# A change to a kernel

A Trainium2 kernel in raw Bass. Each change is traced through the code before it is run; then its result is given, and at the end why.

## The reference

~~~python
import numpy as np
import jax
import jax.numpy as jnp
def _softmax(x, axis=-1):
    return jax.nn.softmax(x, axis=axis)
def _gelu(x):
    return jax.nn.gelu(x, approximate=True)
def _silu(x):
    return jax.nn.silu(x)
def _sigmoid(x):
    return jax.nn.sigmoid(x)
def _layernorm(x, axis=-1, eps=1e-05):
    m = jnp.mean(x, axis=axis, keepdims=True)
    v = jnp.var(x, axis=axis, keepdims=True)
    return (x - m) / jnp.sqrt(v + eps)
def _scatter_add(tgt, idx, src, axis=0):
    return tgt.at[idx].add(src)
def _segment_sum(src, seg, n):
    return jax.ops.segment_sum(src, seg, n)
kernel_name = 'mk_prb_d1_jaxref_r8_d2275f'
def setup_inputs(seed: int=0):
    np.random.seed(seed)
    _w = jnp.asarray
    def _L0_attn_setup():
        import jax, jax.numpy as jnp
        import numpy as np
        B, S, E, H = (2, 256, 128, 8)
        DH = E // H
        F = DH // 2
        key = jax.random.key(seed)
        ks = jax.random.split(key, 7)
        sc = E ** (-0.5)
        return {'x': jax.random.normal(ks[0], (B, S, E), dtype=jnp.float32), 'Wq': jax.random.normal(ks[1], (E, E), dtype=jnp.float32) * sc, 'Wk': jax.random.normal(ks[2], (E, E), dtype=jnp.float32) * sc, 'Wv': jax.random.normal(ks[3], (E, E), dtype=jnp.float32) * sc, 'norm_w': jnp.ones((H, DH), dtype=jnp.float32), 'Wo': jax.random.normal(ks[4], (E, E), dtype=jnp.float32) * sc, 'bo': jnp.zeros((E,), dtype=jnp.float32), 'diff_weight': jnp.float32(0.2)}
    _L0_attn_in = _L0_attn_setup()
    def _L0_ffn_setup():
        import jax, jax.numpy as jnp
        import numpy as np
        D_MODEL, FF_DIM = (128, 256)
        N_SHARED, N_ROUTED, TOP_K = (1, 8, 2)
        BATCH, SEQ = (2, 256)
        key = jax.random.key(seed)
        ks = jax.random.split(key, 8)
        init = lambda k, shape: jax.random.normal(k, shape, jnp.float32) * 0.02
        x = jax.random.normal(ks[0], (BATCH, SEQ, D_MODEL), jnp.float32)
        Wg = init(ks[1], (D_MODEL, N_ROUTED))
        Ws1 = init(ks[2], (D_MODEL, FF_DIM))
        Ws3 = init(ks[3], (D_MODEL, FF_DIM))
        Ws2 = init(ks[4], (FF_DIM, D_MODEL))
        We1 = init(ks[5], (N_ROUTED, D_MODEL, FF_DIM))
        We3 = init(ks[6], (N_ROUTED, D_MODEL, FF_DIM))
        We2 = init(ks[7], (N_ROUTED, FF_DIM, D_MODEL))
        return {'x': x, 'Wg': Wg, 'Ws1': Ws1, 'Ws3': Ws3, 'Ws2': Ws2, 'We1': We1, 'We3': We3, 'We2': We2}
    _L0_ffn_in = _L0_ffn_setup()
    _d = {'L0_attn_x': _L0_attn_in['x'], 'L0_attn_Wq': _L0_attn_in['Wq'], 'L0_attn_Wk': _L0_attn_in['Wk'], 'L0_attn_Wv': _L0_attn_in['Wv'], 'L0_attn_norm_w': _L0_attn_in['norm_w'], 'L0_attn_Wo': _L0_attn_in['Wo'], 'L0_attn_bo': _L0_attn_in['bo'], 'L0_attn_diff_weight': _L0_attn_in['diff_weight'], 'L0_ffn_Wg': _L0_ffn_in['Wg'], 'L0_ffn_Ws1': _L0_ffn_in['Ws1'], 'L0_ffn_Ws3': _L0_ffn_in['Ws3'], 'L0_ffn_Ws2': _L0_ffn_in['Ws2'], 'L0_ffn_We1': _L0_ffn_in['We1'], 'L0_ffn_We3': _L0_ffn_in['We3'], 'L0_ffn_We2': _L0_ffn_in['We2']}
    _x0 = _d['L0_attn_x']
    _d['L0_attn_x'] = jax.random.normal(jax.random.fold_in(jax.random.key(seed), 1), (8, 512, 128), dtype=_x0.dtype)
    del _x0
    return _d
def reference(L0_attn_x, L0_attn_Wq, L0_attn_Wk, L0_attn_Wv, L0_attn_norm_w, L0_attn_Wo, L0_attn_bo, L0_attn_diff_weight, L0_ffn_Wg, L0_ffn_Ws1, L0_ffn_Ws3, L0_ffn_Ws2, L0_ffn_We1, L0_ffn_We3, L0_ffn_We2):
    def _L0_attn_ref(x, Wq, Wk, Wv, norm_w, Wo, bo, diff_weight):
        import jax, jax.numpy as jnp
        import numpy as np
        B, S, E, H = (2, 256, 128, 8)
        DH = E // H
        F = DH // 2
        b, s, e = x.shape
        qs = (x @ Wq.T).reshape(b, s, H, 2, F)
        ks_ = (x @ Wk.T).reshape(b, s, H, 2, F)
        vs = (x @ Wv.T).reshape(b, s, H, DH)
        scale = F ** (-0.5)
        scores = jnp.einsum('bqhif,bkhif->ibhqk', qs, ks_) * scale
        atts = jax.nn.softmax(scores, axis=-1)
        att = atts[0] - diff_weight * atts[1]
        o = jnp.einsum('bhqk,bkhe->bqhe', att, vs)
        eps = jnp.finfo(o.dtype).eps
        rms = jax.lax.rsqrt(jnp.mean(o * o, axis=(-2, -1), keepdims=True) + eps)
        normed = (o * rms * norm_w).reshape(b, s, e)
        return (normed @ Wo.T + bo) * (1.0 - diff_weight)
    def _L0_ffn_ref(x, Wg, Ws1, Ws3, Ws2, We1, We3, We2):
        import jax, jax.numpy as jnp
        import numpy as np
        D_MODEL, FF_DIM = (128, 256)
        N_SHARED, N_ROUTED, TOP_K = (1, 8, 2)
        BATCH, SEQ = (2, 256)
        B, S, d = x.shape
        E = Wg.shape[1]
        xf = x.reshape(-1, d)
        T = xf.shape[0]
        gates = jax.nn.sigmoid(xf @ Wg)
        vals, idx = jax.lax.top_k(gates, TOP_K)
        vals = vals / vals.sum(axis=-1, keepdims=True)
        w = jnp.zeros((T, E), x.dtype).at[jnp.arange(T)[:, None], idx].add(vals)
        shared = jax.nn.silu(xf @ Ws1) * (xf @ Ws3) @ Ws2
        h = jax.nn.silu(jnp.einsum('td,edf->tef', xf, We1)) * jnp.einsum('td,edf->tef', xf, We3)
        routed = jnp.einsum('tef,efd,te->td', h, We2, w)
        out = (shared + routed) / (N_SHARED + TOP_K)
        return out.reshape(B, S, d)
    x = L0_attn_x
    xn = _layernorm(x, axis=-1)
    x = x + _L0_attn_ref(xn, L0_attn_Wq, L0_attn_Wk, L0_attn_Wv, L0_attn_norm_w, L0_attn_Wo, L0_attn_bo, L0_attn_diff_weight) + _L0_ffn_ref(xn, L0_ffn_Wg, L0_ffn_Ws1, L0_ffn_Ws3, L0_ffn_Ws2, L0_ffn_We1, L0_ffn_We3, L0_ffn_We2)
    return x
_drawn_inputs = setup_inputs
def setup_inputs(seed=0):
    import zlib
    import numpy as np
    out = dict(_drawn_inputs(seed))
    spreads = {'L0_attn_norm_w': (1.0, 0.2), 'L0_attn_bo': (0.0, 0.1)}
    factors = {'L0_ffn_Wg': 8.0,
     'L0_ffn_Ws1': 8.0,
     'L0_ffn_Ws3': 8.0,
     'L0_ffn_Ws2': 8.0,
     'L0_ffn_We1': 8.0,
     'L0_ffn_We3': 8.0,
     'L0_ffn_We2': 8.0}
    for name, (base, spread) in spreads.items():
        noise = np.random.default_rng([zlib.crc32(name.encode()), seed]).standard_normal(out[name].shape)
        drawn = base * np.exp(spread * noise) if base else spread * noise
        out[name] = jnp.asarray(drawn.astype(out[name].dtype))
    for name, factor in factors.items():
        out[name] = (out[name] * factor).astype(out[name].dtype)
    return out
~~~

## The kernel

This version passes the check below. Parts that the changes do not touch are left out, as marked.

~~~python
import concourse.bass as bass
from concourse import mybir
from contextlib import ExitStack
def differential_attention_moe_block(
    nc: bass.Bass,
    x_in: bass.AP,
    Wq: bass.AP,
    Wk: bass.AP,
    Wv: bass.AP,
    norm_w: bass.AP,
    Wo: bass.AP,
    bo: bass.AP,
# ... lines 13 to 21 left out
):
# ... lines 23 to 27 left out
    AX = mybir.AxisListType.X
    BATCH, SEQ, D = x_in.shape
    H, DH = norm_w.shape
    MAPS = 2
    FD = DH // MAPS
    HM = H * MAPS
    E = We1.shape[0]
    FF = We1.shape[2]
# ... lines 36 to 44 stand in the diff
    GROUPS = HM // 4
    TILES = HM * QT
    UNITS = HM * QT // 2
    VW = 32
    NP = 8
    NHB = 4
    FC = FF // P
    CH = (E + SHARED) * FC
    RCH = E * FC
# ... lines 54 to 66 stand in the diff
        def sb(name, shape, dt=f32):
            return ctx.enter_context(nc.sbuf_tensor(name, shape, dt))
        def pb(name, shape):
            return ctx.enter_context(nc.psum_tensor(name, shape, f32))
        def sem(name):
            return ctx.enter_context(nc.semaphore(name))
        ident = sb("ident", [P, P])
        ident_b = sb("ident_b", [P, P], bf16)
        wqkvT = sb("wqkvT", [P, 3, P])
# ... lines 76 to 87 left out
        w2l = sb("w2l", [P, E + SHARED, FC, D], f32r)
        half = sb("half", [P, QT])
        one = sb("one", [P, 1])
        scrap = sb("scrap", [P, 1])
        rank = sb("rank", [P, QT, E])
        xin = sb("xin", [P, QT, D])
        xc = sb("xc", [P, QT, D])
        sq = sb("sq", [P, QT, D])
        xn = xc
        ln_s = sb("ln_s", [P, 5, QT])
# ... lines 98 to 116 stand in the diff
        o_st = sb("o_st", [P, 2, QT])
        nT = oT[:, GROUPS - 1, :]
        zg = sb("zg", [P, QT, E])
        eg = sb("eg", [P, QT, E])
# ... lines 121 to 133 stand in the diff
        w2 = probs[:, 0:-(-w2n // SEQ), :].rearrange("p a s -> p (a s)")[:, 0:w2n]\
            .rearrange("p (e c d) -> p e c d", c=FC, d=D)
        yT = nT
        res = sb("res", [P, QT, D])
        w_raw = res
        S = [pb(f"S{i}", [P, 2, SEQ]) for i in range(2)]
        ST = [pb(f"ST{i}", [P, SEQ]) for i in range(3)]
        O = pb("O", [P, SEQ])
        def score_banks(more):
# ... lines 143 to 156 stand in the diff
        s_ml = sem("m_loaded")
        s_st, s_p, s_av, s_oe = sem("st_ready"), sem("probs_ready"), sem("av_done"), sem("o_copied")
        s_ot, s_on, s_nT, s_nc = sem("oT_ready"), sem("o_steps"), sem("nT_ready"), sem("nT_copied")
        s_h1, s_h3, s_si, s_hm, s_hw = sem("h1_ready"), sem("h3_ready"), sem("silu_ready"), sem("hid_ready"), sem("hidw_ready")
        s_y, s_yc, s_u = sem("down_done"), sem("y_copied"), sem("u_ready")
        s_rs, s_rp = sem("ln_pow"), sem("rms_pow")
        s_rank, s_warm, s_ones = sem("rank_set"), sem("table_warm"), sem("ones_set")
        s_hh, s_hl = sem("hh_ready"), sem("hl_ready")
        s_xr, s_out, s_ost = sem("xres_loaded"), sem("res_ready"), sem("out_stored")
        block = ctx.enter_context(nc.Block())
        def batches(eng, attend, ffn):
            attend(0, 0, more=True, behind=False)
            with eng.Fori(0, BATCH // 2 - 1) as i:
                for par in range(2):
                    ffn(2 * i + par, par, more=True, prep=True)
                    attend(2 * i + par + 1, 1 - par, more=True, behind=True)
# ... lines 173 to 190 stand in the diff
            for j, w in enumerate((Wq, Wk, Wv, Wo)):
                sp.dma_start(w_raw[:, j, :], w).then_inc(s_wraw, 16)
            sp.dma_start(nw_col[:, :], norm_w.rearrange("h (e o) -> (h e) o", o=1)).then_inc(s_small, 16)
            sp.dma_start(bo_col[:, :], bo.rearrange("(d o) -> d o", o=1)).then_inc(s_small, 16)
            sp.dma_start(dw_col[:, :], diff_weight.partition_broadcast(P)).then_inc(s_small, 16)
            sp.dma_start(wg[:, :], Wg).then_inc(s_small, 16)
            sp.dma_start(w2[:, E, :, :], Ws2.rearrange("(c f) d -> f c d", f=P)).then_inc(s_wbig, 16)
            for c in range(FC):
                sp.dma_start(w2[:, 0:E, c, :], We2[:, c * P:(c + 1) * P, :].rearrange("e f d -> f e d"))\
                  .then_inc(s_wbig, 16)
# ... lines 201 to 216 stand in the diff
            def load_rw(x, par):
                sp.wait_ge(s_rws, 16 * x + 16)
                sp.wait_ge(s_hw, RCH * x)
                for e in range(NRW):
                    sp.dma_start(rwb[:, e, :], w_scr[par, e * SEQ:(e + 1) * SEQ].partition_broadcast(P))\
                      .then_inc(s_rwb[e], 16)
# ... lines 223 to 238 stand in the diff
                sp.wait_ge(s_out, b + 1)
                sp.dma_start(out[b].rearrange("(t p) d -> p t d", p=P), res[:, :, :]).then_inc(s_ost, 16)
            def attend(b, par, more, behind):
                if behind:
                    store_out(b - 1)
                    sp.wait_ge(s_ost, 16 * b)
                    load_res(b)
            def ffn(b, par, more, prep):
                if prep:
# ... lines 248 to 251 left out
                if prep:
                    sp.wait_ge(s_st, TILES * (b + 1))
# ... lines 254 to 256 left out
            batches(sp, attend, ffn)
            store_out(BATCH - 1)
            sp.wait_ge(s_ost, 16 * BATCH)
        @block.gpsimd
        def _(gp):
            nc.gpsimd.memset(half[:, :], -0.5).then_inc(s_half, 1)
            nc.gpsimd.memset(one[:, :], 1.0).then_inc(s_half, 1)
            nc.gpsimd.memset(ident[:, :], 0.0).then_inc(s_id, 1)
            nc.gpsimd.memset(ident_b[:, :], 0.0).then_inc(s_id, 1)
            gp.wait_ge(s_id, 2)
# ... lines 267 to 286 stand in the diff
                gp.wait_ge(s_xs, 2 * x + 1)
                nc.gpsimd.tensor_tensor(xl[par][:, :], xT[:, :], xh[par][:, :].bitcast(f32), ALU.subtract)\
                  .then_inc(s_xs, 1)
            def load_w13(e):
                for side, (ws, we) in enumerate(((Ws1, We1), (Ws3, We3))):
                    gp.dma_start(w13[:, e % NWB, side * FF:(side + 1) * FF], we[e] if e < E else ws)\
                      .then_inc(s_w13l[e % NWB], 16)
            gp.wait_ge(s_half, 2)
            ones = one[:, :].to_broadcast([P, SEQ])
            def norm_pow(x):
                gp.wait_ge(s_ln, LN_STEPS * x + 6)
                nc.gpsimd.tensor_tensor(ln_s[:, 4, :], ln_s[:, 3, :], half[:, :], ALU.pow).then_inc(s_rs, 1)
            def rms_pow(b):
                gp.wait_ge(s_on, OE_STEPS * b + 4 * QT + 3)
                nc.gpsimd.tensor_tensor(o_st[:, 0, :], o_st[:, 1, :], half[:, :], ALU.pow).then_inc(s_rp, 1)
            for i in range(2):
                nc.gpsimd.memset(vop[i][:, :, :, :], 0.0).then_inc(s_v0, 1)
# ... lines 304 to 322 stand in the diff
              .then_inc(s_w2s, 1)
            gp.wait_ge(s_w2s, 1)
            nc.gpsimd.tensor_copy(w2h[:, :, :, :], w2).then_inc(s_w2s, 1)
            gp.wait_ge(s_w2s, 2)
            nc.gpsimd.tensor_tensor(w2l[:, :, :, :], w2, w2h[:, :, :, :].bitcast(f32), ALU.subtract)\
              .then_inc(s_w2s, 1)
            for e in range(E + SHARED):
                gp.wait_ge(s_w13l[e % NWB], 32 * (e // NWB + 1))
                nc.gpsimd.tensor_copy(w13h[:, e, :], w13[:, e % NWB, :]).then_inc(s_w13, 1)
                gp.wait_ge(s_w13, 2 * e + 1)
                nc.gpsimd.tensor_tensor(w13l[:, e, :], w13[:, e % NWB, :], w13h[:, e, :].bitcast(f32), ALU.subtract)\
                  .then_inc(s_w13, 1)
                if e + NWB < E + SHARED:
                    gp.wait_ge(s_w13, 2 * e + 2)
# ... lines 337 to 339 left out
            def ffn(b, par, more, prep):
                for c in range(CH):
                    if prep and c == 3:
                        norm_pow(b + 2)
                    if c < RCH:
                        e = c // FC
                        if c % FC == 0:
                            gp.wait_ge(s_rwb[e % NRW], 16 * (E // NRW) * b + 16 * (e // NRW + 1))
                        gp.wait_ge(s_hm, CH * b + c + 1)
                        nc.gpsimd.tensor_tensor(hid[:, c % NHB, :], hid[:, c % NHB, :], rwb[:, e % NRW, :],
# ... lines 350 to 359 stand in the diff
            batches(gp, attend, ffn)
        @block.scalar
        def _(act):
            def copy_xT(x, first=False):
                act.wait_ge(s_xT, x + 1)
                if not first:
                    act.wait_ge(s_xs, 2 * x)
                    act.wait_ge(s_g, x)
                nc.scalar.activation(xT[:, :], ST[1][:, :], ACT.Copy).then_inc(s_xTc, 1)
# ... lines 369 to 382 stand in the diff
                nc.scalar.activation(vop[par][:, :, :, 0:DH],
                                     ST[1][:, :].rearrange("p (t h e) -> p t h e", t=QT, h=H),
                                     ACT.Copy).then_inc(s_vc, 1)
            def copy_z(x, bank):
                act.wait_ge(s_g, x + 1)
                nc.scalar.activation(zg[:, :, :].rearrange("p t e -> p (t e)"), ST[bank][:, 0:QT * E], ACT.Copy)\
                   .then_inc(s_z, 1)
            def gate_exp(x):
                act.wait_ge(s_z, x + 1)
                act.wait_ge(s_tk, TOP_STEPS * x)
                nc.scalar.activation(eg[:, :, :], zg[:, :, :], ACT.Exp, scale=-1.0).then_inc(s_eg, 1)
            def copy_rwT(x, bank=0):
                act.wait_ge(s_rwT, x + 1)
                act.wait_ge(s_rws, 16 * x)
                nc.scalar.activation(rwT[:, :], ST[bank][0:E, :], ACT.Copy).then_inc(s_rwc, 1)
            def copy_m(n, bank, first=False):
# ... lines 399 to 410 stand in the diff
            copy_q(0, 0, first=True)
            copy_k(0, 0, first=True)
            act.wait_ge(s_v0, 4)
            copy_v(0, 0)
            copy_z(0, 2)
# ... lines 416 to 422 stand in the diff
            copy_m(0, ST[0], first=True)
            def warm(func):
                nc.scalar.activation(scrap[:, :], bos[:, 0:1], func).then_inc(s_warm, 1)
            def attend(b, par, more, behind):
                banks = score_banks(more)
                if not behind:
                    act.wait_ge(s_w2s, 3)
                for s in range(TILES):
                    if behind and s < 2:
                        act.wait_ge(s_hl, CH * b - 1 + s)
                    act.wait_ge(s_st, TILES * b + s + 1)
                    if s >= NP:
                        act.wait_ge(s_av, TILES * b + s - NP + 1)
                    nc.scalar.activation(probs[:, s % NP, :], banks[s % len(banks)], ACT.Exp, scale=SCALE).then_inc(s_p, 1)
# ... lines 437 to 502 left out
        def _(dve):
# ... lines 504 to 506 left out
            def norm_step(x, n, first=False):
                if n == 0:
                    dve.wait_ge(s_xin, 16 * x + 16)
                    V.reduce_sum(ln_s[:, 0, :], xin[:, :, :], AX).then_inc(s_ln, 1)
                if n == 1:
                    dve.wait_ge(s_ln, LN_STEPS * x + 1)
                    V.tensor_scalar(ln_s[:, 1, :], ln_s[:, 0, :], -1.0 / D, None, ALU.mult).then_inc(s_ln, 1)
                if n == 2:
                    dve.wait_ge(s_ln, LN_STEPS * x + 2)
                    if not first:
                        dve.wait_ge(s_xT, x)
                    V.tensor_tensor(xc[:, :, :], xin[:, :, :], per_tile(ln_s[:, 1, :], D), ALU.add).then_inc(s_ln, 1)
                if n == 3:
                    dve.wait_ge(s_ln, LN_STEPS * x + 3)
                    V.tensor_tensor(sq[:, :, :], xc[:, :, :], xc[:, :, :], ALU.mult).then_inc(s_ln, 1)
                if n == 4:
                    dve.wait_ge(s_ln, LN_STEPS * x + 4)
                    V.reduce_sum(ln_s[:, 2, :], sq[:, :, :], AX).then_inc(s_ln, 1)
                if n == 5:
                    dve.wait_ge(s_ln, LN_STEPS * x + 5)
                    V.tensor_scalar(ln_s[:, 3, :], ln_s[:, 2, :], 1.0 / D, LN_EPS, ALU.mult, ALU.add).then_inc(s_ln, 1)
                if n == 6:
# ... lines 529 to 539 stand in the diff
                if n == 0:
                    dve.wait_ge(s_eg, x + 1)
                    V.tensor_scalar(denom, eg[:, :, :], 1.0, None, ALU.add).then_inc(s_tk, 1)
                    return
                dve.wait_ge(s_tk, TOP_STEPS * x + n)
                if n == 1:
                    V.reciprocal(gate, denom).then_inc(s_tk, 1)
                if n == 2:
                    V.reduce_max(max1, gate, AX).then_inc(s_tk, 1)
                if n == 3:
                    V.tensor_tensor(eq, gate, per_tile(max1, E), ALU.is_ge).then_inc(s_tk, 1)
                if n == 4:
                    V.tensor_tensor(cand, eq, rank[:, :, :], ALU.mult).then_inc(s_tk, 1)
                if n == 5:
                    V.reduce_max(rank1, cand, AX).then_inc(s_tk, 1)
                if n == 6:
                    V.tensor_tensor(hot1, cand, per_tile(rank1, E), ALU.is_equal).then_inc(s_tk, 1)
# ... lines 557 to 559 left out
                if n == 8:
                    V.reduce_max(max2, rest, AX).then_inc(s_tk, 1)
                if n == 9:
                    V.tensor_tensor(eq, rest, per_tile(max2, E), ALU.is_ge).then_inc(s_tk, 1)
                if n == 10:
                    V.tensor_tensor(cand, eq, rank[:, :, :], ALU.mult).then_inc(s_tk, 1)
                if n == 11:
                    V.reduce_max(rank2, cand, AX).then_inc(s_tk, 1)
                if n == 12:
                    V.tensor_tensor(hot2, cand, per_tile(rank2, E), ALU.is_equal).then_inc(s_tk, 1)
                if n == 13:
                    V.tensor_tensor(hot, hot1, hot2, ALU.add).then_inc(s_tk, 1)
                if n == 14:
                    V.tensor_tensor(kept, hot, gate, ALU.mult).then_inc(s_tk, 1)
                if n == 15:
                    V.tensor_tensor(total, max1, max2, ALU.add).then_inc(s_tk, 1)
                if n == 16:
                    V.tensor_scalar(scaled, total, float(SHARED + TOPK), None, ALU.mult).then_inc(s_tk, 1)
                if n == 17:
                    V.reciprocal(inv, scaled).then_inc(s_tk, 1)
                if n == 18:
                    if not first:
                        dve.wait_ge(s_rwT, x)
# ... lines 583 to 613 stand in the diff
            V.tensor_scalar(omd[:, :], dw_col[:, :], -1.0, 1.0, ALU.mult, ALU.add).then_inc(s_const, 1)
            dve.wait_ge(s_const, 1)
            V.tensor_scalar(ndw[:, :], dw_col[:, :], -1.0, None, ALU.mult).then_inc(s_const, 1)
            dve.wait_ge(s_const, 2)
            V.tensor_tensor(wos[:, :], nw_col[:, :], omd[:, :], ALU.mult).then_inc(s_const, 1)
            dve.wait_ge(s_const, 3)
            V.tensor_tensor(bos[:, :], bo_col[:, :], omd[:, :], ALU.mult).then_inc(s_const, 1)
            dve.wait_ge(s_const, 4)
# ... lines 622 to 636 stand in the diff
                last = V.memset(rank[:, :, e:e + 1], float(E - e))
            last.then_inc(s_rank, 1)
            dve.wait_ge(s_rank, 1)
            for u in range(UNITS):
                row_max(0, u)
# ... lines 642 to 654 stand in the diff
                V.tensor_tensor(res[:, :, :].rearrange("p t d -> p (t d)"), O[:, :],
                                res[:, :, :].rearrange("p t d -> p (t d)"), ALU.add).then_inc(s_out, 1)
            def attend(b, par, more, behind):
                if more:
                    for u in range(UNITS):
# ... lines 660 to 662 left out
                        if 4 <= u < 4 + TOP_STEPS:
                            top_step(b + 1, u - 4)
                else:
                    residual(b - 1)
                    for g in range(GROUPS):
                        dve.wait_ge(s_av, TILES * b + 16 * (g + 1))
                        V.tensor_copy(oT[:, g, :], O[:, :]).then_inc(s_oe, 1)
            def unpack_step(b, t, n):
                at = OE_STEPS * b + 4 * t
                o = ST[(2, 0)[t % 2]][:, :].rearrange("p (m c) -> p m c", m=HM)
                if n == 0:
                    dve.wait_ge(s_ot, QT * b + t + 1)
                    V.reciprocal(o_inv[:, :].unsqueeze(2), o[:, :, DH:DH + 1]).then_inc(s_on, 1)
                if n == 1:
                    dve.wait_ge(s_on, at + 1)
                    second = o_inv[:, :].rearrange("p (h i) -> p h i", i=MAPS)[:, :, 1:2]
                    V.tensor_scalar(second, second, ndw[:, 0:1], None, ALU.mult).then_inc(s_on, 1)
                if n == 2:
                    dve.wait_ge(s_on, at + 2)
                    V.tensor_tensor(o_sc[:, :, :], o[:, :, 0:DH], per_tile(o_inv[:, :], DH), ALU.mult).then_inc(s_on, 1)
# ... lines 683 to 687 left out
            def rms_step(b, n):
                at = OE_STEPS * b + 4 * QT
# ... lines 690 to 708 left out
            def ffn(b, par, more, prep):
# ... lines 710 to 712 left out
                for c in range(CH):
# ... lines 714 to 751 left out
                        rms_step(b, 1)
                    if c == 13:
                        rms_step(b, 2)
# ... lines 755 to 763 stand in the diff
            residual(BATCH - 1)
        @block.tensor
        def _(pe):
            mm, tr = nc.tensor.matmul, nc.tensor.transpose
            def tiles_T(dst, src, idn, s):
                for t in range(QT):
                    last = tr(dst[:, t * P:(t + 1) * P], src(t), idn)
                last.then_inc(s, 1)
            def do_xT(x, bank):
                pe.wait_ge(s_ln, LN_STEPS * x + LN_STEPS)
                tiles_T(ST[bank][:, :], lambda t: xn[:, t, :], ident[:, :], s_xT)
            def project(x, j, bank, s):
                pe.wait_ge(s_xTc, x + 1)
                mm(ST[bank][:, :], wqkvT[:, j, :], xT[:, :], start=True, stop=True).then_inc(s, 1)
            def do_v(x, bank):
                for t in range(QT):
                    last = mm(ST[bank][:, t * P:(t + 1) * P], xT[:, t * P:(t + 1) * P], wqkvT[:, 2, :],
                              start=True, stop=True)
                last.then_inc(s_v, 1)
            def do_g(x, bank):
                for t in range(QT):
                    last = mm(ST[bank][:, t * E:(t + 1) * E], xT[:, t * P:(t + 1) * P], wg[:, :],
                              start=True, stop=True)
                last.then_inc(s_g, 1)
            def do_rwT(x, bank=0):
                pe.wait_ge(s_tk, TOP_STEPS * x + TOP_STEPS)
# ... lines 790 to 803 stand in the diff
                    mm(O[:, 0:P], ident_b[:, :], ident_b[:, :], start=True, stop=True)
            pe.wait_ge(s_id, 4)
            keep_busy(BUSY_ID)
            pe.wait_ge(s_wraw, 64)
            for j in range(4):
                last = tr(ST[0][:, j * P:(j + 1) * P], w_raw[:, j, :], ident[:, :])
# ... lines 810 to 814 left out
            pe.wait_ge(s_woT, 1)
            project(0, 1, 0, s_k)
            do_v(0, 1)
# ... lines 818 to 829 stand in the diff
                if u == 3:
                    pe.wait_ge(s_z, 1)
                    project(1, 0, 2, s_q)
                if u == 5:
                    pe.wait_ge(s_kr, 1)
# ... lines 835 to 837 left out
                if u == 9:
                    pe.wait_ge(s_qr, 2)
# ... lines 840 to 843 left out
                if u == EARLY_UNIT + MS_STEPS + 1:
                    pe.wait_ge(s_kr, 2)
                    do_mT(0, ST[0])
            def finish(b):
                pe.wait_ge(s_yc, b + 1)
                tiles_T(O[:, :], lambda t: yT[:, t * P:(t + 1) * P], ident[:, :], s_u)
            def score_tile(b, par, s, more):
                banks = score_banks(more)
                if s == 0:
                    pe.wait_ge(s_rwc, b + 1)
                if s == 0 and more:
                    pe.wait_ge(s_vc, b + 2)
                    pe.wait_ge(s_z, b + 2)
# ... lines 857 to 873 stand in the diff
                if not behind:
                    for s in range(3):
                        start_attend(b, par, more, behind, s)
                for quad in range(GROUPS * QT + 1):
                    if quad < GROUPS * QT:
                        for s in range(4 * quad, 4 * quad + 4):
                            if not behind and s == EARLY * QT:
                                pe.wait_ge(s_ml, 2 * MD)
# ... lines 882 to 887 left out
                    if quad:
# ... lines 889 to 895 left out
                        for j in range(4):
                            s = 4 * (quad - 1) + j
                            pe.wait_ge(s_p, TILES * b + s + 1)
                            mm(O[VW * j:VW * (j + 1), :], vop[par][:, t, (4 * g + j) // MAPS, :],
                               probs[:, s % NP, :], start=(t == 0), stop=(t == QT - 1),
                               tile_position=(0, VW * j)).then_inc(s_av, 1)
# ... lines 902 to 911 left out
            def ffn(b, par, more, prep):
# ... lines 913 to 916 left out
                for c in range(CH):
# ... lines 918 to 921 left out
                    for side, s in ((0, s_h1), (1, s_h3)):
                        at = slice(side * FF + c % FC * P, side * FF + c % FC * P + P)
# ... lines 924 to 1004 left out
~~~

## The check

Each version is built for the chip and then run in the instruction-level simulator with its race detector on. The run must end, and the outputs must be finite and agree with the reference within bounds. A version can fail by a data race, a semaphore race, a deadlock, NaN or inf, wrong values, a read of memory that it has not written, or a refusal by the build. The simulator fills memory that was never written with NaN and refuses most reads of bytes that still belong to an earlier tile.

## Change 1, to the kernel above

~~~diff
--- before.py
+++ after.py
@@ -36,9 +36,12 @@
     TOPK, SHARED = 2, 1
     P = 128
     QT = SEQ // P
-    PARTS = 3
-    TERMS = PARTS * PARTS * FD
+    PARTS = 2
+    TERMS = PARTS * PARTS * FD + 1
     ROWS = TERMS + PARTS
+    BAND = 64
+    HALVES = P // BAND
+    COLS = HM // HALVES
     SCALE = float(FD) ** -0.5
     LN_EPS = 1e-5
     RMS_EPS = 2.0 ** -23
@@ -54,13 +57,13 @@
     NRW = 4
     NWB = 2
     LAG = 3
-    QK = 16 * PARTS * PARTS
-    MD = 16 * PARTS
+    QK = 16 * PARTS * PARTS * HALVES
+    MD = 16 * PARTS * HALVES
     FINISH = 4
     EARLY = HM // 2
     EARLY_UNIT = 2 * EARLY + 2
     BUSY_ID, BUSY_W = 28, 40
-    LN_STEPS, TOP_STEPS, MS_STEPS, OE_STEPS = 7, 19, 5, 4 * QT + 4
+    LN_STEPS, TOP_STEPS, MS_STEPS, OE_STEPS = 7, 19, 3, 4 * QT + 4
     w_scr = nc.dram_tensor("w_scr", (2, E * SEQ), f32, kind="Internal").ap()
     ctx = ExitStack()
     with ctx:
@@ -98,19 +101,19 @@
         xT = sb("xT", [P, SEQ])
         xh = [sb(f"xh{i}", [P, SEQ], f32r) for i in range(2)]
         xl = [sb(f"xl{i}", [P, SEQ], f32r) for i in range(2)]
-        qparts = sb("qparts", [P, PARTS, SEQ], bf16)
-        kparts = sb("kparts", [P, PARTS, SEQ], bf16)
-        ones_b = sb("ones_b", [PARTS, SEQ], bf16)
-        qop = [sb(f"qop{i}", [ROWS, HM, SEQ], bf16) for i in range(2)]
-        kop = [sb(f"kop{i}", [ROWS, HM, SEQ], bf16) for i in range(2)]
+        qparts = sb("qparts", [P, PARTS, SEQ], f32r)
+        kparts = sb("kparts", [P, PARTS, SEQ], f32r)
+        qop = [sb(f"qop{i}", [P, COLS, SEQ], f32r) for i in range(2)]
+        kop = [sb(f"kop{i}", [P, COLS, SEQ], f32r) for i in range(2)]
         vop = [sb(f"vop{i}", [P, QT, H, VW]) for i in range(2)]
         rowmax = sb("rowmax", [P, HM, QT])
-        mpad = sb("mpad", [P, QT, P], bf16)
-        mparts = mpad[:, :, 0:PARTS * HM].rearrange("p t (a m) -> p t a m", a=PARTS)
-        mres = sb("mres", [P, QT, 2, HM])
-        mrows = sb("mrows", [PARTS * HM, SEQ], bf16)
+        mparts = sb("mparts", [P, QT, PARTS, HALVES, COLS], f32r)
+        mres = sb("mres", [P, QT, HALVES, COLS])
+        rows = sb("rows", [PARTS * HM + E, SEQ])
+        mrows = rows[0:PARTS * HM, :]
         probs = sb("probs", [P, NP, SEQ])
         oT = sb("oT", [P, GROUPS, SEQ])
+        pads = oT[0:1 + PARTS, 0, :]
         o_inv = sb("o_inv", [P, HM])
         o_sc = sb("o_sc", [P, HM, DH])
         o_n = sb("o_n", [P, QT, D])
@@ -121,13 +124,11 @@
         tk = sb("tk", [P, 9, QT, E])
         tks = sb("tks", [P, 8, QT])
         rw = sb("rw", [P, QT, E])
-        rwT = sb("rwT", [E, SEQ])
+        rwT = rows[PARTS * HM:PARTS * HM + E, :]
         rwb = sb("rwb", [P, NRW, SEQ])
         sil = sb("sil", [P, 2, SEQ])
         w13 = sil
         hid = probs[:, 0:NHB, :]
-        qres = probs[:, NP - 2, :]
-        kres = probs[:, NP - 1, :]
         hh = sb("hh", [P, 2, SEQ], f32r)
         hl = sb("hl", [P, 2, SEQ], f32r)
         w2n = (E + SHARED) * FC * D
@@ -143,14 +144,14 @@
             return [st[:, :] for st in ST] + ([] if more else [S[n][:, i, :] for n in range(2) for i in range(2)])
         s_wraw, s_small, s_wbig = sem("w_raw_loaded"), sem("small_loaded"), sem("w_big_loaded")
         s_id, s_wT, s_wTc, s_const = sem("ident_set"), sem("wT_ready"), sem("wT_copied"), sem("const_steps")
-        s_half, s_pad, s_v0, s_w13, s_kone = sem("half_set"), sem("pad_set"), sem("v_set"), sem("w13_split"), sem("k_ones_set")
+        s_half, s_v0, s_w13, s_pads = sem("half_set"), sem("v_set"), sem("w13_split"), sem("pad_rows_loaded")
         s_w13l = [sem(f"w13_loaded{n}") for n in range(NWB)]
         s_woT, s_w2s = sem("woT_ready"), sem("w2_scaled")
         s_xin, s_ln, s_xT, s_xTc, s_xs = sem("x_loaded"), sem("ln_steps"), sem("xT_ready"), sem("xT_copied"), sem("x_split")
         s_q, s_k, s_v, s_g = sem("q_ready"), sem("k_ready"), sem("v_ready"), sem("g_ready")
         s_q1, s_k1, s_vc, s_z = sem("q1_ready"), sem("k1_ready"), sem("v_copied"), sem("z_copied")
-        s_qr, s_kr, s_q3, s_k3 = sem("q_res"), sem("k_res"), sem("q_split"), sem("k_split")
-        s_k0, s_ql, s_kl = sem("k0_last_part_loaded"), [sem("q_loaded0"), sem("q_loaded1")], [sem("k_loaded0"), sem("k_loaded1")]
+        s_qr, s_kr = sem("q_res"), sem("k_res")
+        s_ql, s_kl = [sem("q_loaded0"), sem("q_loaded1")], [sem("k_loaded0"), sem("k_loaded1")]
         s_eg, s_tk, s_rwT, s_rwc = sem("gate_exp"), sem("top_steps"), sem("rwT_ready"), sem("rwT_copied")
         s_rws, s_rwb = sem("rw_stored"), [sem(f"rw_loaded{n}") for n in range(NRW)]
         s_s, s_mx, s_ms, s_mT, s_mc = sem("s_ready"), sem("max_ready"), sem("max_split"), sem("mT_ready"), sem("m_copied")
@@ -173,18 +174,19 @@
             ffn(BATCH - 2, 0, more=True, prep=False)
             attend(BATCH - 1, 1, more=False, behind=True)
             ffn(BATCH - 1, 1, more=False, prep=False)
-        def q_rows(x, par):
+        def op_rows(x, par):
             return QK // 2 * (x - par) + QK
-        def k_rows(x, par):
-            return QK // 2 * (x - par) + QK - (16 * PARTS if par == 0 else 0)
-        def lay_part(eng, x, par, a, s_first, s_parts, parts, op, s_rows, step, turn):
+        def lay_part(eng, x, par, a, s_hi, s_lo, parts, op, s_rows, places):
             if a == 0:
-                eng.wait_ge(s_first, x + 1)
+                eng.wait_ge(s_hi, x + 1)
             else:
-                eng.wait_ge(s_parts, 3 * x + 2 * a - 1)
-            for r in range(PARTS):
-                at = (step * a + turn * r) * FD
-                eng.dma_start(op[par][at:at + FD, :, :], parts[:, a, :]).then_inc(s_rows[par], 16)
+                eng.wait_ge(s_lo, x + 1)
+            for r in places[a]:
+                for h in range(HALVES):
+                    at = h * BAND + r * FD
+                    eng.dma_start(op[par][at:at + FD, :, :].bitcast(f32),
+                                  parts[h * BAND:(h + 1) * BAND, a, :].bitcast(f32)).then_inc(s_rows[par], 16)
+        q_places, k_places = ((0, 1), (2, 3)), ((0, 2), (1, 3))
         @block.sync
         def _(sp):
             sp.dma_start(xin[:, :, :], x_in[0].rearrange("(t p) d -> p t d", p=P)).then_inc(s_xin, 16)
@@ -201,16 +203,18 @@
             def load_x(x):
                 sp.wait_ge(s_ln, LN_STEPS * (x - 1) + 3)
                 sp.dma_start(xin[:, :, :], x_in[x].rearrange("(t p) d -> p t d", p=P)).then_inc(s_xin, 16)
-            def lay_qk(x, par, k_parts=PARTS):
+            def lay_qk(x, par):
                 for a in range(PARTS):
-                    lay_part(sp, x, par, a, s_q1, s_q3, qparts, qop, s_ql, step=PARTS, turn=1)
-                for a in range(k_parts):
-                    lay_part(sp, x, par, a, s_k1, s_k3, kparts, kop, s_kl, step=1, turn=PARTS)
-            def lay_m(n, par, m0=0, m1=HM):
+                    lay_part(sp, x, par, a, s_q1, s_qr, qparts, qop, s_ql, q_places)
+                for a in range(PARTS):
+                    lay_part(sp, x, par, a, s_k1, s_kr, kparts, kop, s_kl, k_places)
+            def lay_m(n, par, c0=0, c1=COLS):
                 sp.wait_ge(s_mc, n + 1)
                 for a in range(PARTS):
-                    sp.dma_start(qop[par][TERMS + a:TERMS + a + 1, m0:m1, :], mrows[a * HM + m0:a * HM + m1, :])\
-                      .then_inc(s_ml, 16)
+                    for h in range(HALVES):
+                        at, src = h * BAND + TERMS + a, (a * HALVES + h) * COLS
+                        sp.dma_start(qop[par][at:at + 1, c0:c1, :].bitcast(f32),
+                                     mrows[src + c0:src + c1, :]).then_inc(s_ml, 16)
             def store_rw(x, par):
                 sp.wait_ge(s_rwc, x + 1)
                 sp.dma_start(w_scr[par].rearrange("(e t) -> e t", e=E), rwT[:, :]).then_inc(s_rws, 16)
@@ -223,16 +227,20 @@
             def load_res(b):
                 sp.dma_start(res[:, :, :], x_in[b].rearrange("(t p) d -> p t d", p=P)).then_inc(s_xr, 16)
             load_x(1)
-            sp.wait_ge(s_ones, 1)
+            sp.wait_ge(s_ones, 2)
             for i in range(2):
-                sp.dma_start(kop[i][TERMS:ROWS, :, :], ones_b[:, :].unsqueeze(1).to_broadcast([PARTS, HM, SEQ]))\
-                  .then_inc(s_kone, 16)
-            lay_qk(0, 0, k_parts=PARTS - 1)
+                for h in range(HALVES):
+                    at = h * BAND + TERMS - 1
+                    sp.dma_start(kop[i][at:at + 1 + PARTS, :, :].bitcast(f32),
+                                 pads.unsqueeze(1).to_broadcast([1 + PARTS, COLS, SEQ])).then_inc(s_pads, 16)
+                    sp.dma_start(qop[i][at:at + 1, :, :].bitcast(f32),
+                                 pads[0:1, :].unsqueeze(1).to_broadcast([1, COLS, SEQ])).then_inc(s_pads, 16)
+            lay_qk(0, 0)
             lay_qk(1, 1)
             store_rw(0, 0)
             load_rw(0, 0)
-            lay_m(0, 0, 0, EARLY)
-            lay_m(1, 0, EARLY, HM)
+            lay_m(0, 0, 0, EARLY // HALVES)
+            lay_m(1, 0, EARLY // HALVES, COLS)
             sp.wait_ge(s_wT, 1)
             load_res(0)
             def store_out(b):
@@ -267,20 +275,6 @@
             for m in (ident, ident_b):
                 nc.gpsimd.affine_select(out=m[:, :], in_=m[:, :], compare_op=ALU.not_equal, fill=1.0, base=0,
                                         pattern=[[-1, P]], channel_multiplier=1).then_inc(s_id, 1)
-            def split(x, n, s_res, s_parts, parts, r):
-                if n == 0:
-                    gp.wait_ge(s_res, x + 1)
-                    nc.gpsimd.tensor_tensor(parts[:, 1, :], r, ones, ALU.mult).then_inc(s_parts, 1)
-                if n == 1:
-                    gp.wait_ge(s_parts, 3 * x + 1)
-                    nc.gpsimd.tensor_tensor(r, r, parts[:, 1, :], ALU.subtract).then_inc(s_parts, 1)
-                if n == 2:
-                    gp.wait_ge(s_parts, 3 * x + 2)
-                    nc.gpsimd.tensor_tensor(parts[:, 2, :], r, ones, ALU.mult).then_inc(s_parts, 1)
-            def split_q(x, n):
-                split(x, n, s_qr, s_q3, qparts, qres)
-            def split_k(x, n):
-                split(x, n, s_kr, s_k3, kparts, kres)
             def split_x(x, par):
                 gp.wait_ge(s_xTc, x + 1)
                 nc.gpsimd.tensor_tensor(xh[par][:, :], xT[:, :], ones, ALU.mult).then_inc(s_xs, 1)
@@ -304,19 +298,11 @@
             gp.wait_ge(s_v0, 2)
             for i in range(2):
                 nc.gpsimd.memset(vop[i][:, :, :, DH:DH + 1], 1.0).then_inc(s_v0, 1)
-            nc.gpsimd.memset(mpad[:, :, :], 0.0).then_inc(s_pad, 1)
             norm_pow(0)
-            for n in range(3):
-                split_q(0, n)
-            lay_part(gp, 0, 0, PARTS - 1, s_k1, s_k3, kparts, kop, [s_k0], step=1, turn=PARTS)
             norm_pow(1)
             for e in range(NWB):
                 load_w13(e)
             split_x(0, 0)
-            for n in range(3):
-                split_q(1, n)
-            for n in range(3):
-                split_k(1, n)
             split_x(1, 1)
             gp.wait_ge(s_wbig, 16 * (1 + FC))
             nc.gpsimd.tensor_scalar(w2[:, E, :, :], w2[:, E, :, :], 1.0 / (SHARED + TOPK), None, ALU.mult)\
@@ -350,10 +336,6 @@
                                                 ALU.mult).then_inc(s_hw, 1)
                     if c == 13:
                         rms_pow(b)
-                    if prep and 8 <= c < 11:
-                        split_q(b + 2, c - 8)
-                    if prep and 11 <= c < 14:
-                        split_k(b + 2, c - 11)
                 if prep:
                     gp.wait_ge(s_h3, CH * (b + 1))
                     split_x(b + 2, par)
@@ -369,14 +351,12 @@
             def copy_q(x, par, first=False):
                 act.wait_ge(s_q, x + 1)
                 if not first:
-                    act.wait_ge(s_ql[1 - par], q_rows(x - 1, 1 - par))
+                    act.wait_ge(s_ql[1 - par], op_rows(x - 1, 1 - par))
                 nc.scalar.activation(qparts[:, 0, :], ST[2][:, :], ACT.Copy).then_inc(s_q1, 1)
-            def copy_k(x, par, first=False, second=False):
+            def copy_k(x, par, first=False):
                 act.wait_ge(s_k, x + 1)
                 if not first:
-                    act.wait_ge(s_kl[1 - par], k_rows(x - 1, 1 - par))
-                if second:
-                    act.wait_ge(s_k0, 16 * PARTS)
+                    act.wait_ge(s_kl[1 - par], op_rows(x - 1, 1 - par))
                 nc.scalar.activation(kparts[:, 0, :], ST[0][:, :], ACT.Copy).then_inc(s_k1, 1)
             def copy_v(x, par):
                 act.wait_ge(s_v, x + 1)
@@ -399,12 +379,12 @@
                 act.wait_ge(s_mT, n + 1)
                 if not first:
                     act.wait_ge(s_ml, MD * n)
-                nc.scalar.activation(mrows[:, :], bank[0:PARTS * HM, 0:SEQ // 2].bitcast(bf16), ACT.Copy)\
+                nc.scalar.activation(mrows[:, :], bank[0:PARTS * HM, :], ACT.Copy)\
                    .then_inc(s_mc, 1)
             act.wait_ge(s_wT, 1)
             for j in range(2):
-                nc.scalar.activation(wqkvT[:, j, :].rearrange("p (f m) -> p m f", m=HM),
-                                     ST[0][:, j * P:(j + 1) * P].rearrange("p (m f) -> p m f", m=HM),
+                nc.scalar.activation(wqkvT[:, j, :].rearrange("p (i f h) -> p i f h", i=HALVES, f=FD),
+                                     ST[0][:, j * P:(j + 1) * P].rearrange("p (h i f) -> p i f h", i=HALVES, f=FD),
                                      ACT.Copy).then_inc(s_wTc, 1)
             nc.scalar.activation(wqkvT[:, 2, :], ST[0][:, 2 * P:3 * P], ACT.Copy).then_inc(s_wTc, 1)
             copy_xT(0, first=True)
@@ -416,7 +396,7 @@
             gate_exp(0)
             copy_xT(1)
             copy_q(1, 1)
-            copy_k(1, 1, second=True)
+            copy_k(1, 1)
             copy_v(1, 1)
             copy_z(1, 2)
             copy_rwT(0, 1)
@@ -529,11 +509,10 @@
                     dve.wait_ge(s_ln, LN_STEPS * x + 6)
                     dve.wait_ge(s_rs, x + 1)
                     V.tensor_tensor(xn[:, :, :], xc[:, :, :], per_tile(ln_s[:, 4, :], D), ALU.mult).then_inc(s_ln, 1)
-            def residue(x, s_first, s_done, s_parts, parts, r, bank, first=False):
-                dve.wait_ge(s_first, x + 1)
-                if not first:
-                    dve.wait_ge(s_parts, 3 * x)
-                V.tensor_tensor(r, ST[bank][:, :], parts[:, 0, :], ALU.subtract).then_inc(s_done, 1)
+            def residue(x, s_hi, s_lo, parts, bank):
+                dve.wait_ge(s_hi, x + 1)
+                V.tensor_tensor(parts[:, 1, :], ST[bank][:, :], parts[:, 0, :].bitcast(f32), ALU.subtract)\
+                 .then_inc(s_lo, 1)
             def top_step(x, n, first=False):
                 gate, eq, cand, hot1, rest, hot2, hot, kept, denom = [tk[:, j, :, :] for j in range(9)]
                 max1, rank1, max2, rank2, total, scaled, inv = [tks[:, j, :] for j in range(7)]
@@ -583,31 +562,25 @@
                     V.tensor_tensor(rw[:, :, :], kept, per_tile(inv, E), ALU.mult).then_inc(s_tk, 1)
             def row_max(x, u):
                 dve.wait_ge(s_s, UNITS * x + u + 1)
-                V.reduce_max(rowmax[:, u // 2, u % 2 * 2:u % 2 * 2 + 2], S[u % 2][:, :, :], AX).then_inc(s_mx, 1)
-            def max_step(layout, x, n, m0=0, m1=HM, first=False):
-                m = rowmax[:, m0:m1, :].rearrange("p m t -> p t m")
-                p1, p2, p3 = [mparts[:, :, a, m0:m1] for a in range(PARTS)]
-                r1, r2 = [mres[:, :, a, m0:m1] for a in range(PARTS - 1)]
+                V.reduce_max(rowmax[:, u // QT * HALVES:(u // QT + 1) * HALVES, u % QT], S[u % 2][:, :, :], AX).then_inc(s_mx, 1)
+            def max_step(layout, x, n, c0=0, c1=COLS, first=False):
+                m = rowmax[:, HALVES * c0:HALVES * c1, :].rearrange("p (c i) t -> p t i c", i=HALVES)
+                p1, p2 = [mparts[:, :, a, :, c0:c1] for a in range(PARTS)]
+                r1 = mres[:, :, :, c0:c1]
                 if n == 0:
-                    if first:
-                        dve.wait_ge(s_pad, 1)
-                    else:
+                    if not first:
                         dve.wait_ge(s_mT, layout)
-                    dve.wait_ge(s_mx, UNITS * x + 2 * m1)
+                    dve.wait_ge(s_mx, UNITS * x + QT * c1)
                     V.tensor_scalar(p1, m, -1.0, None, ALU.mult).then_inc(s_ms, 1)
                 if n == 1:
                     dve.wait_ge(s_ms, MS_STEPS * layout + 1)
-                    V.tensor_tensor(r1, m, p1, ALU.add).then_inc(s_ms, 1)
+                    V.tensor_tensor(r1, m, p1.bitcast(f32), ALU.add).then_inc(s_ms, 1)
                 if n == 2:
                     dve.wait_ge(s_ms, MS_STEPS * layout + 2)
                     V.tensor_scalar(p2, r1, -1.0, None, ALU.mult).then_inc(s_ms, 1)
-                if n == 3:
-                    dve.wait_ge(s_ms, MS_STEPS * layout + 3)
-                    V.tensor_tensor(r2, r1, p2, ALU.add).then_inc(s_ms, 1)
-                if n == 4:
-                    dve.wait_ge(s_ms, MS_STEPS * layout + 4)
-                    V.tensor_scalar(p3, r2, -1.0, None, ALU.mult).then_inc(s_ms, 1)
-            V.memset(ones_b[:, :], 1.0).then_inc(s_ones, 1)
+            V.memset(pads, 1.0).then_inc(s_ones, 1)
+            dve.wait_ge(s_ones, 1)
+            V.memset(pads[0:1, :], 0.0).then_inc(s_ones, 1)
             for n in range(LN_STEPS):
                 norm_step(0, n, first=True)
             dve.wait_ge(s_small, 64)
@@ -622,15 +595,9 @@
             dve.wait_ge(s_wTc, 3)
             V.tensor_scalar(woT[:, :], ST[0][:, 3 * P:4 * P], wos[:, 0:1], None, ALU.mult).then_inc(s_woT, 1)
             norm_step(1, 0)
-            residue(0, s_q1, s_qr, s_q3, qparts, qres, 2, first=True)
+            residue(0, s_q1, s_qr, qparts, 2)
             norm_step(1, 1)
-            residue(0, s_k1, s_kr, s_k3, kparts, kres, 0, first=True)
-            dve.wait_ge(s_kr, 1)
-            V.tensor_copy(kparts[:, 1, :], kres).then_inc(s_k3, 1)
-            dve.wait_ge(s_k3, 1)
-            V.tensor_tensor(kres, kres, kparts[:, 1, :], ALU.subtract).then_inc(s_k3, 1)
-            dve.wait_ge(s_k3, 2)
-            V.tensor_copy(kparts[:, 2, :], kres).then_inc(s_k3, 1)
+            residue(0, s_k1, s_kr, kparts, 0)
             for n in range(2, LN_STEPS):
                 norm_step(1, n)
             for e in range(E):
@@ -642,13 +609,13 @@
                 if u < TOP_STEPS:
                     top_step(0, u, first=True)
                 if u == 5:
-                    residue(1, s_q1, s_qr, s_q3, qparts, qres, 2)
+                    residue(1, s_q1, s_qr, qparts, 2)
                 if u == 7:
-                    residue(1, s_k1, s_kr, s_k3, kparts, kres, 0)
+                    residue(1, s_k1, s_kr, kparts, 0)
                 if 0 <= u - EARLY_UNIT < MS_STEPS:
-                    max_step(0, 0, u - EARLY_UNIT, 0, EARLY, first=True)
+                    max_step(0, 0, u - EARLY_UNIT, 0, EARLY // HALVES, first=True)
             for n in range(MS_STEPS):
-                max_step(1, 0, n, EARLY, HM)
+                max_step(1, 0, n, EARLY // HALVES, COLS)
             def residual(b):
                 dve.wait_ge(s_u, b + 1)
                 dve.wait_ge(s_xr, 16 * b + 16)
@@ -755,9 +722,9 @@
                     if c == 14:
                         rms_step(b, 3)
                     if prep and c == 7:
-                        residue(b + 2, s_q1, s_qr, s_q3, qparts, qres, 2)
+                        residue(b + 2, s_q1, s_qr, qparts, 2)
                     if prep and c == 8:
-                        residue(b + 2, s_k1, s_kr, s_k3, kparts, kres, 0)
+                        residue(b + 2, s_k1, s_kr, kparts, 0)
                 rest_hid(b, CH - 2)
                 rest_hid(b, CH - 1)
             batches(dve, attend, ffn)
@@ -790,14 +757,15 @@
                 tiles_T(ST[bank][0:E, :], lambda t: rw[:, t, :], ident[:, :], s_rwT)
             def do_mT(n, bank):
                 pe.wait_ge(s_ms, MS_STEPS * n + MS_STEPS)
-                tiles_T(bank[:, 0:SEQ // 2].bitcast(bf16), lambda t: mpad[:, t, :], ident_b[:, :], s_mT)
-            def score_unit(x, par, u, half, first=False):
-                if half == 0 and (u >= 2 or not first):
+                tiles_T(bank[0:PARTS * HM, :],
+                        lambda t: mparts[:, t, :, :, :].rearrange("p a i c -> p (a i c)").bitcast(f32), ident[:, :], s_mT)
+            def score_unit(x, par, u, h, opens, first=False):
+                if opens and (u >= 2 or not first):
                     pe.wait_ge(s_mx, UNITS * x + u - 1)
-                t = u % 2 * 2 + half
-                ins = mm(S[u % 2][:, half, :], qop[par][0:TERMS, u // 2, t * P:(t + 1) * P],
-                         kop[par][0:TERMS, u // 2, :], start=True, stop=True)
-                if half == 1:
+                c, t, at = u // QT, u % QT, h * BAND
+                ins = mm(S[u % 2][:, h, :], qop[par][at:at + TERMS, c, t * P:(t + 1) * P],
+                         kop[par][at:at + TERMS, c, :], start=True, stop=True, tile_position=(at, 0))
+                if not opens:
                     ins.then_inc(s_s, 1)
             def keep_busy(n):
                 for _ in range(n):
@@ -818,12 +786,12 @@
             pe.wait_ge(s_small, 64)
             pe.wait_ge(s_qr, 1)
             do_g(0, 2)
-            pe.wait_ge(s_ql[0], q_rows(0, 0))
-            pe.wait_ge(s_kl[0], k_rows(0, 0))
-            pe.wait_ge(s_k0, 16 * PARTS)
+            pe.wait_ge(s_pads, 16 * 4 * HALVES)
+            pe.wait_ge(s_ql[0], op_rows(0, 0))
+            pe.wait_ge(s_kl[0], op_rows(0, 0))
             for u in range(UNITS):
-                for half in range(2):
-                    score_unit(0, 0, u, half, first=True)
+                for h in range(HALVES):
+                    score_unit(0, 0, u, h, opens=h == 0, first=True)
                 if u == 1:
                     pe.wait_ge(s_vc, 1)
                     do_xT(1, 1)
@@ -857,17 +825,18 @@
                 if s >= len(banks):
                     pe.wait_ge(s_p, TILES * b + s + 1 - len(banks))
                 m, t = s // (4 * QT) * 4 + s % 4, s // 4 % QT
-                mm(banks[s % len(banks)], kop[par][:, m, t * P:(t + 1) * P], qop[par][:, m, :],
-                   start=True, stop=True).then_inc(s_st, 1)
+                h = m % HALVES
+                at, c = h * BAND, m // HALVES
+                mm(banks[s % len(banks)], kop[par][at:at + ROWS, c, t * P:(t + 1) * P], qop[par][at:at + ROWS, c, :],
+                   start=True, stop=True, tile_position=(at, 0)).then_inc(s_st, 1)
                 if more:
-                    score_unit(b + 1, 1 - par, s // 2, s % 2)
+                    score_unit(b + 1, 1 - par, s // 2, 1 - h, opens=h == 0)
             def start_attend(b, par, more, behind, s):
                 if s == 0:
-                    pe.wait_ge(s_kone, 32)
                     pe.wait_ge(s_ml, MD * b + (2 * MD if behind else MD))
                     if more:
-                        pe.wait_ge(s_ql[1 - par], q_rows(b + 1, 1 - par))
-                        pe.wait_ge(s_kl[1 - par], k_rows(b + 1, 1 - par))
+                        pe.wait_ge(s_ql[1 - par], op_rows(b + 1, 1 - par))
+                        pe.wait_ge(s_kl[1 - par], op_rows(b + 1, 1 - par))
                 score_tile(b, par, s, more)
             def attend(b, par, more, behind):
                 pe.wait_ge(s_vc, b + 1)
~~~

### Trace

1. The hunks in order.
 - Constants: PARTS 3 to 2, TERMS 2*2*8+1 = 33, ROWS 35, BAND 64, HALVES 2, COLS 8, QK 16*4*2 = 128, MD 64, MS_STEPS 3.
 - Buffers: `qparts`, `kparts`, `qop` and `kop` become f32r. `mpad` gives way to `mparts` as its own tensor. `rows` holds `mrows` and `rwT`; `pads` lies in `oT`. `qres` and `kres` go.
 - Semaphores: `s_pad`, `s_kone`, `s_q3`, `s_k3`, `s_k0` go; `s_pads` comes.
 - `lay_part`, `op_rows`, `lay_qk`, `lay_m`: new row placement over two 64-partition bands.
 - Sync: pad rows loaded into `kop` and `qop`; column ranges for `lay_m`.
 - GpSimd: the splits, one `lay_part` and `memset(mpad)` removed.
 - Scalar: waits of `copy_q`/`copy_k`, `copy_m`, the weight permutation.
 - Vector: `residue`, `row_max`, `max_step`, the `pads` memsets.
 - Tensor: `do_mT`, `score_unit`, `score_tile`, `s_pads` wait.

2. Space. `qop` and `kop` were 16*512*2 = 16384 bytes per partition each and are 8*512*4 = 16384 now. The parts grow by 2048 in all; `ones_b` frees 1024, `mpad` to `mparts` 512, `mres` 256, `mrows` with `rwT` 1024. The total shrinks by 768 bytes.

3. Head order. The weight copy writes column i*64 + f*8 + h from h*16 + i*8 + f. Projected partitions 64i..64i+63 then hold f outer, h inner. `lay_part` sends `parts[h * BAND:(h + 1) * BAND, a, :]`, 64x512 values, to 8 partitions of 8x512. Partition f, column head: correct. Map m = 2*head + i, and `c = m // HALVES`, `h = m % HALVES` in `score_tile` agree.

4. Products. q places ((0,1),(2,3)), k places ((0,2),(1,3)): place 0 hi*hi, 1 hi*lo, 2 lo*hi, 3 lo*lo. All four are present once. Rows 0..31 are data and row 32 comes from `pads[0:1]`, zero on both sides. Rows 33 and 34 are the maxima against ones. `kop` gets rows 32..34 from `pads`, which `memset(pads, 1.0)` and then `memset(pads[0:1, :], 0.0)` fill with a wait between; Sync waits for `s_ones` 2. Every row read by the 33-row and 35-row matmuls is written.

5. Counts. q of one x takes 2*2*2 = 8 DMAs, 128. `op_rows(0,0)` = 128, `op_rows(2,0)` = 256, `op_rows(1,1)` = 128. Pads take 2*2*2 = 8 DMAs, 128 = 16*4*2. `lay_m` takes 4 DMAs, 64 = MD. All equal the full totals.

6. Do removed waits leave a hole in the parts buffers? `residue(1)` overwrites `qparts[:, 1, :]` while the DMAs of x=0 may read it. It waits for `s_q1` 2, and `copy_q(1, 1)` waited `s_ql[0]` >= 128 first, which includes the low-part DMAs. The same chain holds for k. PSUM reuse still waits for `s_qr` or `s_kr`, which now follow the low-part write.

7. `pads` aliases `oT[0:3, 0, :]`. The printed write of `oT` waits for `s_av`; PE raises that only after its `s_pads` 128 wait. Ordered there; the other `oT` writer's lines are left out.

8. Row tiles. `tile_position=(at, 0)` with start partition 0 or 64 and 33 or 35 rows fits a 64-row tile. The Trainium skill's page "TensorE: Matmul & The Clock Gate" wants the position to match the operands' start partition; it does. Could two row tiles meet in one PSUM bank? In `score_unit`, `S[u % 2][:, h, :]` is one bank per h, always tile h. In `score_tile` the ST matmul with h is paired with an S matmul of 1-h in another bank, and reuse of the banks of `score_banks` waits for `s_p`. No meeting.

9. S pairing. s=0: h=0, unit half 1, opens, waits for `s_mx`. s=1: h=1, unit half 0, increments `s_s`. At s=63, h=1, unit 31 closes. `row_max` writes `rowmax[:, 2c:2c+2, t]` with c = u//4, t = u%4, two values per partition. Matmuls complete in issue order, so the one increment covers both halves.

10. The first maxima layout. EARLY = 8, so `max_step(0, 0, u - EARLY_UNIT, 0, EARLY // HALVES, first=True)` runs with c0=0, c1=4 at u=18, 19, 20. It waits for `s_mx` >= 16, satisfied by units 0..15, columns 0..3. It writes `mparts[:, :, a, :, 0:4]` for a=0 and 1. That is 16 of the 32 values per t.

11. At u = 18+3+1 = 22, PE calls `do_mT(0, ST[0])`, waits for `s_ms` 3, and transposes `mparts[:, t, :, :, :].rearrange("p a i c -> p (a i c)")`. All 32 columns are read, those with c = 4..7 among them. Who wrote these? The old code had `nc.gpsimd.memset(mpad[:, :, :], 0.0).then_inc(s_pad, 1)` and `max_step` waited for `s_pad`. Both are deleted, and `mparts` is a newly created tensor with no memset in the diff. Unchanged hidden lines could not use the new tensor except under the old view's name.

12. Could `max_step(1, 0, n, 4, 8)` fill them in time? It comes after the unit loop on Vector, and its n=0 does `dve.wait_ge(s_mT, layout)` with layout 1. `s_mT` reaches 1 only when `do_mT(0)` has finished. The unwritten read therefore precedes the write on every schedule.

13. Where do these values go? Each stays in its own output row: rows a*16+i*8+c, c=4..7. `copy_m(0, ST[0], first=True)` copies all 32 rows, and `lay_m(0, 0, 0, 4)` forwards only c 0..3. Later layouts overwrite everything. The final outputs would not see them, but the transpose has already read bytes never written, which the simulator holds as NaN.

14. The remaining layout arithmetic holds. Row (a*2+h)*8+c matches `src`. Tiles s<32 have m 0..7, c 0..3, covered by the first `lay_m`; tile 32 waits for 2*MD. `rwT` at partitions 32..39 starts on a quadrant boundary and is disjoint from `mrows`.

15. Weighing. Counts, orders, banks and values close. One fault is certain on every schedule: at unit 22 of the prologue, the transposes of `do_mT(0)` read columns c=4..7 of `mparts`, which only the later `max_step(1)` writes. The forecast is a refused read of unwritten memory; a NaN report on the same instruction is the nearest alternative, since the fill itself is NaN.

Verdict before the run: it reads memory that it has not written, or goes out of bounds (chance of passing: 8 in 100).

### Result

The version produced NaN or inf.

~~~text
NonfiniteError: ST0 has 8192 nan elements, 50%
~~~

## Why change 1 failed

Another version passed the same check. Against the failing version:

~~~diff
--- before.py
+++ after.py
@@ -144,7 +144,7 @@
             return [st[:, :] for st in ST] + ([] if more else [S[n][:, i, :] for n in range(2) for i in range(2)])
         s_wraw, s_small, s_wbig = sem("w_raw_loaded"), sem("small_loaded"), sem("w_big_loaded")
         s_id, s_wT, s_wTc, s_const = sem("ident_set"), sem("wT_ready"), sem("wT_copied"), sem("const_steps")
-        s_half, s_v0, s_w13, s_pads = sem("half_set"), sem("v_set"), sem("w13_split"), sem("pad_rows_loaded")
+        s_half, s_pad, s_v0, s_w13, s_pads = sem("half_set"), sem("max_parts_set"), sem("v_set"), sem("w13_split"), sem("pad_rows_loaded")
         s_w13l = [sem(f"w13_loaded{n}") for n in range(NWB)]
         s_woT, s_w2s = sem("woT_ready"), sem("w2_scaled")
         s_xin, s_ln, s_xT, s_xTc, s_xs = sem("x_loaded"), sem("ln_steps"), sem("xT_ready"), sem("xT_copied"), sem("x_split")
@@ -298,6 +298,7 @@
             gp.wait_ge(s_v0, 2)
             for i in range(2):
                 nc.gpsimd.memset(vop[i][:, :, :, DH:DH + 1], 1.0).then_inc(s_v0, 1)
+            nc.gpsimd.memset(mparts[:, :, :, :, :].bitcast(f32), 0.0).then_inc(s_pad, 1)
             norm_pow(0)
             norm_pow(1)
             for e in range(NWB):
@@ -568,7 +569,9 @@
                 p1, p2 = [mparts[:, :, a, :, c0:c1] for a in range(PARTS)]
                 r1 = mres[:, :, :, c0:c1]
                 if n == 0:
-                    if not first:
+                    if first:
+                        dve.wait_ge(s_pad, 1)
+                    else:
                         dve.wait_ge(s_mT, layout)
                     dve.wait_ge(s_mx, UNITS * x + QT * c1)
                     V.tensor_scalar(p1, m, -1.0, None, ALU.mult).then_inc(s_ms, 1)
~~~

The rule is the check's: never-written memory holds NaN, and a version can fail by NaN, here by those in `ST0`. `mparts` replaced `mpad`, and both `nc.gpsimd.memset(mpad[:, :, :], 0.0)` and the first `dve.wait_ge(s_pad, 1)` were removed. The first `max_step` writes only columns c 0 to 3: 2 parts x 2 halves x 4 = 16 of 32 values per t. `do_mT(0, ST[0])` transposes all 32. The other 16 come from `max_step(1, 0, n, ...)`, whose `dve.wait_ge(s_mT, layout)` needs that transpose finished.

Sixteen rows x 512 columns are 8192 NaN, 50% of the 32 x 512 = 16384 elements that `copy_m` reads from `ST[0]`. A single transpose writes only 32 x 128 = 4096, so the report likely comes at that copy; the message does not name the instruction.

Hunk 2 zeroes all of `mparts`. Hunks 1 and 3 declare `s_pad` and order the first write after the memset. The read is now defined, but the zeros reach no output.

On a chip (not run) only the checker objects. Each input column of a transpose becomes its own output row, `lay_m(0, 0, 0, EARLY // HALVES)` forwards only c 0 to 3, and the next layout fills the rest before `lay_m(1, 0, EARLY // HALVES, COLS)` reads it.

The trace in hindsight. The cause was right, but the kind of failure put first was not. Steps 10 to 12 decided it: 16 of 32 values written, all 32 transposed at unit 22, and the later writer held behind `s_mT` 1. The recount agrees with the message's 8192 and 50%.

Step 15 is false in "The forecast is a refused read of unwritten memory": the run reported NaN in `ST0`, which that step held only as the nearest alternative. Its placing of such a report "on the same instruction", the transposes, is likely false too, since 8192 is more than one transpose writes. Step 13 already had the fill as NaN and all 32 rows copied.

Step 7 rests partly on left-out lines for the other `oT` writer. The passing version leaves the changes of steps 2 to 9 and 14 in place, and its simulator run raised nothing on them.

To carry over. When a padded, zeroed tensor is replaced by an exactly sized one, compare the columns that the first partial write fills with those that the first full-width transpose reads. Check whether the removed memset supplied the difference, even where no output uses it.
